# A change to a kernel

A Trainium2 kernel in raw Bass. Each change is traced through the code before it is run; then its result is given, and at the end why.

## The inputs

From the reference program:

~~~python
kernel_name = 'mk_lm_tower_d1_tok_ids256_r4_a0401b'
~~~

The reference program's inputs, by name, type and shape:

~~~text
x: int32 [1, 2048]
L0_tok_emb: float32 [64, 128]
L0_tok_pos: float32 [8, 128]
L0_tok_lw1: float32 [128, 256]
L0_tok_lb1: float32 [256]
L0_tok_lw2: float32 [256, 128]
L0_tok_lb2: float32 [128]
L0_tok_lln_g: float32 [128]
L0_tok_lln_b: float32 [128]
L0_tok_pool_w: float32 [128, 128]
L0_tok_pool_b: float32 [128]
L0_tok_msg_w1: float32 [256, 128]
L0_tok_msg_b1: float32 [128]
L0_tok_msg_w2: float32 [128, 128]
L0_tok_msg_b2: float32 [128]
L0_tok_upd_w1: float32 [256, 128]
L0_tok_upd_b1: float32 [128]
L0_tok_upd_w2: float32 [128, 128]
L0_tok_upd_b2: float32 [128]
L0_tok_mln_g: float32 [128]
L0_tok_mln_b: float32 [128]
L0_tok_bc_w: float32 [128, 128]
L0_tok_bc_b: float32 [128]
L0_tok_fln_g: float32 [128]
L0_tok_fln_b: float32 [128]
L0_tok_head_w: float32 [128, 64]
L0_attn_qkv_w: float32 [64, 192]
L0_attn_qkv_b: float32 [192]
L0_attn_proj_w: float32 [64, 64]
L0_attn_proj_b: float32 [64]
L0_attn_rpb_table: float32 [127, 8]
L0_ffn_W_fx: float32 [64, 512]
L0_ffn_b_fx: float32 [512]
L0_ffn_W_x: float32 [64, 512]
L0_ffn_b_x: float32 [512]
L0_ffn_W_slice: float32 [64, 64]
L0_ffn_b_slice: float32 [64]
L0_ffn_W_q: float32 [64, 64]
L0_ffn_W_k: float32 [64, 64]
L0_ffn_W_v: float32 [64, 64]
L0_ffn_W_out: float32 [512, 64]
L0_ffn_b_out: float32 [64]
L0_ffn_temperature: float32 [1, 8, 1, 1]
~~~

## The kernel

This version passes the check below. Parts that the changes do not touch are left out, as marked.

~~~python
from contextlib import ExitStack
import concourse.bass as bass
from concourse import mybir
ALU = mybir.AluOpType
ACT = mybir.ActivationFunctionType
F32 = mybir.dt.float32
BF16 = mybir.dt.bfloat16
I32 = mybir.dt.int32
AX = mybir.AxisListType
P = 128
T = 2048
V = 64
C = 8
D = 128
N = T // C
PAIRS = C // 2
ROUNDS = 3
DIST = 5
H = 8
DH = V // H
BINS = 127
G = 64
DF = 64
TILES = T // P
SPAN = 512
SPANS = T // SPAN
HG = 4
EPS = 1e-5
RSQRT_SEED = float(0x5F3759DF)
LEFT, RIGHT = 192, -190
BAND = LEFT - RIGHT
STRIP = BAND + P
SHIFT_ROW = 64
PROBS = 6
LAG = 2
VW = DH + 1
FAST_RANGE = -1.0
FAR = 2 * T
Q_PARTS = [0, 0, 0, 1, 1, 2]
K_PARTS = [0, 1, 2, 0, 1, 0]
SLOTS = 6 * DH
ATT_STEPS = SPANS * 2 * TILES
PACKS = {
# ... lines 44 to 53 left out
def segments(span, J):
    x0 = span * SPAN - J * P
    a = min(max(RIGHT - x0, 0), SPAN)
    b = min(max(LEFT - x0, 0), SPAN)
    return [(lo, hi, kind) for lo, hi, kind in ((0, a, 2), (a, b, 0), (b, SPAN, 1)) if hi > lo]
def band(span, J):
    for lo, hi, kind in segments(span, J):
        if kind == 0:
            return lo, hi, span * SPAN - J * P + lo - RIGHT
    return None
def step_order():
    blocks = [range(4 * b, 4 * b + 4) for b in range(SPANS)]
    order = [(0, g, J) for block in blocks for g in range(2) for J in block]
    for c in range(1, SPANS):
        far = [J for J in range(TILES) if not band(c, J)]
        near = [J for J in range(TILES) if band(c, J)]
        js = []
        while far or near:
            js += [q.pop(0) for q in (far, near) if q]
        order += [(c, g, J) for g in range(2) for J in js]
    return order
def tower(nc, ids_dram, line_in, far_in, packs, out):
    with ExitStack() as ctx:
        def sb(name, shape, dt=F32):
            return ctx.enter_context(nc.sbuf_tensor(name, shape, dt))
        pk = {}
        W = {}
# ... lines 81 to 87 left out
        ident = W["ident"]
        wT = sb("wT", [P, 4, T])
# ... lines 90 to 92 left out
        def carve(host, n):
            flat, at = hosts[host]
            hosts[host][1] += n
            return flat[:, at:at + n]
        onehot = carve("wT", C * N).rearrange("p (c n) -> p c n", c=C)
# ... lines 98 to 100 left out
        local = carve("wT", PAIRS * D).rearrange("p (a d) -> p a d", a=PAIRS)
# ... lines 102 to 130 left out
        att = xa
        xT = sb("xT", [P, T])
        ids = xT[:, 0:PAIRS * N].bitcast(I32)
        wn = sb("wn", [P, 4, H * G])
        qk, rest = wn[:, 0:2, :], wn[:, 2:4, :]
        parts = sb("parts", [P, 2, 3, SPAN], BF16)
        squares = sb("squares", [P, P])
# ... lines 138 to 147 left out
        Qs = sb("Qs", [P, 2, H, SPAN], BF16)
        Ks = sb("Ks", [P, SPANS, H, SPAN], BF16)
# ... lines 150 to 155 left out
        wc = sb("wc", [P, H * G])
        vo_fold = sb("vo_fold", [P, H * V])
        qk_fold = [pk["early"][:, 0:4 * P], pk["mlp"][:, 0:4 * P]]
        m8 = sb("m8", [P, 4, H])
        s8 = sb("s8", [P, 4, H])
        z = sb("z", [P, 4, V + 2])
        Pf = prob[:, :, :, :].rearrange("p a b t -> p (a b t)")
# ... lines 163 to 172 left out
        ps = ctx.enter_context(nc.psum_tensor("ps", [P, 8, 512], F32))
        parts_dram = nc.dram_tensor("parts_dram", (SPANS, 3, DH, 2, H, SPAN), BF16, kind="Internal").ap()
        far_dram = nc.dram_tensor("far_dram", (H, P, FAR), F32, kind="Internal").ap()
        line_dram = nc.dram_tensor("line_dram", (H, P, STRIP), F32, kind="Internal").ap()
        names = """early_in ids_in mlp_in msg_in attn_in ffn_in line_in line_out strip_in
        dve_step pool_step z_ok z_T zT_in hid_mm hid_ok local_mm local_ok sel_ok mean_mm mean_ok pool_mm hm_ok
        fold_in fold_mm fold_ok nbr_mm self_mm self_ok pre_ok gel_raw gel_ok upd_mm upd_ok res_mm zn_ok zn_T
        pick_mm pick_ok slice_mm slice_ok vo_mm vo_ok temp_ok line_ok line_exp ends_in ends_mm ends_ok bc_mm comb_ok
# ... lines 181 to 187 left out
        S = {n: ctx.enter_context(nc.semaphore(n)) for n in names}
        class Chain:
            def __init__(self, eng, name):
                self.eng = eng
                self.go_on(name)
            def go_on(self, name):
                self.sem, self.n = S[name], 0
            def __call__(self, ins):
                self.n += 1
                ins.then_inc(self.sem, 1)
                self.eng.wait_ge(self.sem, self.n)
        def bank(b):
            return ps[:, b, :]
# ... lines 201 to 203 left out
        for n, (c, g, J) in enumerate(steps):
            first.setdefault(2 * c + g, n)
            last[2 * c + g] = n
        QKV_AT = [None, 1, 4, 7]
        BASE = [2 * TILES * (c + 1) for c in range(SPANS)]
        block = ctx.enter_context(nc.Block())
        @block.sync
        def _(sp):
            sp.dma_start(pk["early"][:, :], packs["early"]).then_inc(S["early_in"], 16)
            for half in range(2):
                sp.dma_start(ids[half * V:(half + 1) * V, :], ids_dram[half].partition_broadcast(V)
                             ).then_inc(S["ids_in"], 16)
            sp.dma_start(pk["mlp"][:, :], packs["mlp"]).then_inc(S["mlp_in"], 16)
            sp.dma_start(pk["msg"][:, :], packs["msg"]).then_inc(S["msg_in"], 16)
            sp.dma_start(line[:, :], line_in).then_inc(S["line_in"], 16)
            sp.dma_start(pk["attn"][:, :], packs["attn"]).then_inc(S["attn_in"], 16)
            sp.dma_start(pk["ffn"][:, :], packs["ffn"]).then_inc(S["ffn_in"], 16)
            sp.dma_start(pk["small"][:, :], packs["small"]).then_inc(S["ffn_in"], 16)
            sp.dma_start(fxT, packs["fx"]).then_inc(S["fx_in"], 16)
            sp.wait_ge(S["line_exp"], 1)
            sp.dma_start(line_dram, line[:, :].unsqueeze(1).to_broadcast([H, P, STRIP])).then_inc(S["line_out"], 16)
            sp.wait_ge(S["line_out"], 16)
            sp.dma_start(strip[:, :, :], bass.AP(line_dram.tensor, P - 1, [[STRIP - 1, P], [P * STRIP, H], [1, BAND]])
                         ).then_inc(S["strip_in"], 16)
            sp.wait_ge(S["zero_ok"], 3)
            def load_queries(c):
                at = 0
                for part, run in ((0, 3), (1, 2), (2, 1)):
                    sp.dma_start(Qs[at * DH:(at + run) * DH, c % 2, :, :].rearrange("p h t -> p (h t)"),
                                 parts_dram[c, part, :, 0].rearrange("d h t -> d (h t)").unsqueeze(0)
                                 .to_broadcast([run, DH, H * SPAN])).then_inc(S[f"q_in{c}"], 16)
                    at += run
            for c in range(SPANS):
                sp.wait_ge(S["parts_ok"], c + 1)
                for part in range(3):
                    sp.dma_start(parts_dram[c, part].rearrange("d s h t -> (s h) d t"), parts[:, c % 2, part, :]
                                 ).then_inc(S["parts_out"], 16)
                sp.wait_ge(S["parts_out"], 48 * (c + 1))
                at = 0
                for run in (3, 2, 1):
                    sp.dma_start(Ks[at * DH:(at + run) * DH, c, :, :].rearrange("p h t -> p (h t)"),
                                 parts_dram[c, 0:run, :, 1].rearrange("a d h t -> (a d) (h t)")
                                 ).then_inc(S[f"k_in{c}"], 16)
                    at += run
                if c < 2:
                    load_queries(c)
            sp.wait_ge(S["path_ok"], 1)
            is_fast = sp.value_load(fast[0:1, 0:1], min_val=0, max_val=1)
            with sp.If(is_fast != 0):
                for c in range(2, SPANS):
                    sp.wait_ge(S["scores"], (c - 1) * 2 * TILES * 2)
                    load_queries(c)
            with sp.Else():
                for h in range(H):
                    sp.dma_start(far_dram[h], far_in[h:h + 1, :].to_broadcast([P, FAR])).then_inc(S["far_out"], 16)
                for c in range(SPANS):
                    if c >= 2:
                        sp.wait_ge(S["row_done"], (c - 1) * 4 * H + 1)
                        load_queries(c)
            for pr in range(2):
                ts = slice(8 * pr, 8 * pr + 8)
                sp.wait_ge(S["y_done"], pr + 1)
                sp.dma_start(out.rearrange("b (t p) v -> p (b t) v", p=P)[:, ts, :], final[:, ts, :]
                             ).then_inc(S["out_done"], 16)
            sp.wait_ge(S["out_done"], 32)
        @block.gpsimd
        def _(pool):
            nc.gpsimd.memset(Ks[:, :, :, :].rearrange("p c h t -> p (c h t)").bitcast(F32), 0.0).then_inc(S["zero_ok"], 1)
            pool.wait_ge(S["zero_ok"], 1)
            nc.gpsimd.memset(Ks[SHIFT_ROW:SHIFT_ROW + 32, :, :, :], 1.0).then_inc(S["zero_ok"], 1)
            pool.wait_ge(S["zero_ok"], 2)
            nc.gpsimd.memset(Qs[:, :, :, :].rearrange("p b h t -> p (b h t)").bitcast(F32), 0.0
                             ).then_inc(S["zero_ok"], 1)
            nc.gpsimd.memset(xa[:, :, V + 1:P], 0.0).then_inc(S["zero_ok"], 1)
            nc.gpsimd.memset(xa[:, :, V:V + 1], 1.0).then_inc(S["zero_ok"], 1)
            pool.wait_ge(S["attn_in"], 16)
            nc.gpsimd.tensor_tensor(squares[:, :], W["qk_w"], W["qk_w"], ALU.mult).then_inc(S["sq_ok"], 1)
            pool.wait_ge(S["shift_val"], 1)
            for b in range(2):
                nc.gpsimd.tensor_scalar(Qs[SHIFT_ROW:SHIFT_ROW + 32, b, :, :].rearrange("p h t -> p (h t)"),
                                        Ks[SHIFT_ROW:SHIFT_ROW + 32, 0, :, :].rearrange("p h t -> p (h t)"),
                                        shift[SHIFT_ROW:SHIFT_ROW + 32, 5:6], None, ALU.mult).then_inc(S["shift_ok"], 1)
            pool.wait_ge(S["shift_ok"], 2)
            pool.wait_ge(S["ends_ok"], 1)
            pool.wait_ge(S["fold2_ok"], 3)
            for kind in range(2):
                nc.gpsimd.tensor_copy(vals[:, 1 + kind, :, :, DH:VW],
                                      ends[:, kind, :].unsqueeze(1).unsqueeze(3).to_broadcast([P, TILES, H, 1])
                                      ).then_inc(S["vals_ok"], 1)
            for c in range(SPANS):
                pool.wait_ge(S["v_ok"], c + 1)
                for kind in range(2):
                    nc.gpsimd.tensor_tensor(vals[:, 1 + kind, 4 * c:4 * c + 4, :, 0:DH],
                                            vals[:, 0, 4 * c:4 * c + 4, :, 0:DH],
                                            ends[:, kind, :].unsqueeze(1).unsqueeze(3).to_broadcast([P, 4, H, DH]),
                                            ALU.mult).then_inc(S["vals_ok"], 1)
            def divided(k):
                wk = wn[:, k % 4, :].rearrange("p (h g) -> p h g", h=H)
                pool.wait_ge(S["sexp_sum"], k + 1)
                nc.gpsimd.tensor_tensor(wk, wk, s8[:, k % 4, :].unsqueeze(2).to_broadcast([P, H, G]), ALU.mult
                                        ).then_inc(S["w_ok"], 1)
            for k in range(TILES):
                divided(k)
        @block.tensor
        def _(pe):
            mm = nc.tensor.matmul
            tr = nc.tensor.transpose
            pe.wait_ge(S["z_ok"], 1)
            for a in range(PAIRS):
                t = tr(bank(0)[:, a * P:(a + 1) * P], h0[:, a, :], ident)
            t.then_inc(S["z_T"], 1)
            pe.wait_ge(S["mlp_in"], 16)
            pe.wait_ge(S["zT_in"], 1)
            for k in range(2):
                mm(bank(1 + k), W["lw1"][:, k * D:(k + 1) * D], zt, start=True, stop=True).then_inc(S["hid_mm"], 1)
# ... lines 319 to 329 left out
                    t = mm(bank(3)[:, a * D:(a + 1) * D], hid[:, k, a * P:(a + 1) * P], W["lw2"][:, k * D:(k + 1) * D],
                           start=(a == 0 and k == 0), stop=(a == PAIRS - 1 and k == 1), skip_group_check=True)
            t.then_inc(S["local_mm"], 1)
            pe.wait_ge(S["local_ok"], 1)
            pe.wait_ge(S["sel_ok"], 1)
            for c in range(C):
                t = mm(bank(4)[:, 0:N], local[:, c // 2, :], onehot[:, c, :], start=(c == 0), stop=(c == C - 1))
            t.then_inc(S["mean_mm"], 1)
            pe.wait_ge(S["mean_ok"], 1)
            mm(bank(5)[:, 0:N], W["pool_w"], mean_c[:, :], start=True, stop=True).then_inc(S["pool_mm"], 1)
            for r in range(ROUNDS):
# ... lines 341 to 350 left out
                if r == 0:
                    pe.wait_ge(S["ffn_in"], 32)
                    pe.wait_ge(S["fold_ok"], 1)
                    mm(bank(5)[0:DF, :], W["w_vT"], W["w_out"], start=True, stop=True).then_inc(S["vo_mm"], 1)
# ... lines 355 to 372 left out
                    t = mm(bank(2)[:, lo:N], msg_upd[:, :], gel[:, j, lo:N], start=False, stop=(j == DIST - 1),
                           skip_group_check=True)
                t.then_inc(S["upd_mm"], 1)
                pe.wait_ge(S["upd_ok"], r + 1)
                for b in range(2):
                    t = mm(bank(3)[:, b * D:(b + 1) * D], upd_g[:, b * P:(b + 1) * P], W["upd_w2"], start=False,
                           stop=(b == 1), skip_group_check=True)
                t.then_inc(S["res_mm"], 1)
                if r < 2:
                    if r == 0:
                        pe.wait_ge(S["vo_ok"], 1)
                        pe.wait_ge(S["qk2_ok"], 1)
                    else:
                        pe.wait_ge(S["gf_ok"], 2)
# ... lines 387 to 408 left out
                               skip_group_check=True)
                        if h % 4 == 3:
                            t.then_inc(S["fold2_mm"], 1)
                pe.wait_ge(S["zn_ok"], r + 1)
                for b in range(2):
                    t = tr(bank(4)[:, b * P:(b + 1) * P], zn[:, b, :], ident)
                t.then_inc(S["zn_T"], 1)
            pe.wait_ge(S["hm_ok"], ROUNDS + 1)
            mm(bank(0)[:, 0:N], W["bc_w"], hm[:, :], start=True, stop=True).then_inc(S["bc_mm"], 1)
            pe.wait_ge(S["ends_in"], 1)
            mm(bank(4)[:, 0:2 * H], W["ones"][0:H, :], end_diag[:, :], start=True, stop=True).then_inc(S["ends_mm"], 1)
            cT = combT.rearrange("p n c -> p (n c)")
            for k in range(TILES):
                if k % 4 == 0:
                    pe.wait_ge(S["comb_ok"], k // 4 + 1)
                if k >= 4:
                    pe.wait_ge(S["nat_ok"], k - 3)
                mm(bank(k % 4)[:, 0:P + V], cT[:, k * P:(k + 1) * P], head_rhs[:, :], start=True, stop=True
                   ).then_inc(S["head_mm"], 1)
            pe.wait_ge(S["attn_in"], 16)
            pe.wait_ge(S["fold2_ok"], 3)
            def rows_turned(c):
                pe.wait_ge(S["xa_ok"], c + 1)
                if c >= 1:
                    pe.wait_ge(S["v_ok"], c)
                for s in range(4):
                    t = tr(bank(4)[:, s * P:(s + 1) * P], xa[:, 4 * c + s, :], ident)
                t.then_inc(S["x_T"], 1)
            def qkv(c):
                pe.wait_ge(S["xT_ok"], c + 1)
                if c >= 1:
                    pe.wait_ge(S["qk_ok"], 2 * c)
                mm(bank(5), W["qk_w"], xT[:, c * SPAN:(c + 1) * SPAN], start=True, stop=True).then_inc(S["qk_mm"], 1)
                for s in range(4):
                    t = mm(bank(4)[:, s * V:(s + 1) * V], xT[:, (4 * c + s) * P:(4 * c + s + 1) * P], W["v_w"],
                           start=(s == 0), stop=(s == 3), skip_group_check=True)
                t.then_inc(S["v_mm"], 1)
            rows_turned(0)
            qkv(0)
            pe.wait_ge(S["shift_ok"], 2)
            band_total = [0]
            def scores(n, pr):
                c, g, J = steps[n]
                s = 2 * n + pr
                if n == first[2 * c] and pr == 0:
                    pe.wait_ge(S[f"q_in{c}"], 16 * 3)
                if c == 0:
                    pe.wait_ge(S[f"k_in{J // 4}"], 16 * 3)
                if s >= 2:
                    pe.wait_ge(S["exp_done"], s - 1)
                for i in range(2):
                    h = HG * g + 2 * pr + i
                    t = mm(bank(2 * pr + i), Ks[:, J // 4, h, J % 4 * P:(J % 4 + 1) * P], Qs[:, c % 2, h, :],
                           start=True, stop=True)
                t.then_inc(S["scores"], 1)
            def values(n, half):
                c, g, J = steps[n]
                grp = 2 * c + g
# ... lines 467 to 488 left out
            def turn(grp):
                pe.wait_ge(S["osb_ok"], grp + 1)
                for s in range(4):
                    t = tr(bank(6 + grp % 2)[:, s * P:(s + 1) * P], osb[:, grp % 2, s * P:(s + 1) * P], ident)
                t.then_inc(S["att_T"], 1)
            def att_turned(c, b):
                pe.wait_ge(S["att_norm"], 2 * c + 2)
                if c == 0:
                    pe.wait_ge(S["v_ok"], SPANS)
                    pe.wait_ge(S["qk_ok"], 2 * SPANS)
                else:
                    pe.wait_ge(S["wT_ok"], 4 * c)
                    pe.wait_ge(S["z_read"], c)
                for s in range(4):
                    t = tr(bank(b)[:, s * P:(s + 1) * P], att[:, 4 * c + s, :], ident)
                t.then_inc(S["a_T"], 1)
            def projection(c, b):
                pe.wait_ge(S["aT_ok"], c + 1)
                for s in range(4):
                    t = mm(bank(b)[:, s * V:(s + 1) * V], xT[:, (4 * c + s) * P:(4 * c + s + 1) * P], W["proj_w"],
                           start=(s == 0), stop=(s == 3), skip_group_check=True)
                t.then_inc(S["proj_mm"], 1)
            def x2_turned(c, b):
                pe.wait_ge(S["xa2_ok"], c + 1)
                for s in range(4):
                    t = tr(bank(b)[:, s * P:(s + 1) * P], xa[:, 4 * c + s, :], ident)
                t.then_inc(S["x2_T"], 1)
            def slice_logits(k, b, last_read):
                pe.wait_ge(S["x2T_ok"], k // 4 + 1)
                if last_read:
                    pe.wait_ge(S["slog_read"], last_read)
                mm(bank(b), xT[:, k * P:(k + 1) * P], wc[:, :], start=True, stop=True).then_inc(S["slog_mm"], 1)
            def weights_turned(k, b, last_read):
                pe.wait_ge(S["w_ok"], k + 1)
                pe.wait_ge(S["slog_read"], 4 * (k // 4) + 4)
                if last_read:
                    pe.wait_ge(S["wT_ok"], last_read)
                for a in range(4):
                    t = tr(bank(b)[:, a * P:(a + 1) * P], wn[:, k % 4, a * P:(a + 1) * P], ident)
                t.then_inc(S["w_T"], 1)
            def slice_sums(c, b):
                pe.wait_ge(S["wT_ok"], 4 * c + 4 if c < SPANS - 1 else 4 * c)
                for s in range(4):
                    for a in range(4):
                        t = mm(bank(b)[:, a * P:a * P + V + 2], wn[:, s, a * P:(a + 1) * P],
                               xa[:, 4 * c + s, 0:V + 2], start=(s == 0 and a == 0), stop=(s == 3 and a == 3),
                               skip_group_check=True)
                t.then_inc(S["z_mm"], 1)
            work = {}
            def at(n, f, *args):
                work.setdefault(n, []).append((f, args))
# ... lines 540 to 556 left out
            def general(c):
                pe.wait_ge(S[f"q_in{c}"], 16 * 3)
                with pe.Fori(0, H) as h:
                    with pe.Fori(0, 4) as q:
# ... lines 561 to 587 left out
            with pe.Else():
# ... lines 589 to 591 left out
                pe.wait_ge(S["v_ok"], SPANS)
                pe.wait_ge(S["qk_ok"], 2 * SPANS)
                for c in range(SPANS):
                    pe.wait_ge(S[f"k_in{c}"], 16 * 3)
                for c in range(SPANS):
                    if c >= 1:
                        pe.wait_ge(S["wT_ok"], 4 * c)
                        pe.wait_ge(S["z_read"], c)
                    general(c)
# ... lines 601 to 609 left out
            c = SPANS - 1
            att_turned(c, 0)
            projection(c, 1)
            x2_turned(c, 2)
            for s in range(4):
                slice_logits(4 * c + s, 3 + s, 0)
            for s in range(4):
                weights_turned(4 * c + s, (0, 1, 2, 7)[s], 0)
            pe.wait_ge(S["slog_read"], TILES)
            slice_sums(c, 3)
            pe.wait_ge(S["z_div"], 1)
            for a in range(4):
                t = tr(bank(4)[0:V + 2, a * P:(a + 1) * P], z[:, a, :], ident)
            t.then_inc(S["z_T2"], 1)
            pe.wait_ge(S["zT_ok"], 1)
            for h in range(H):
                t = mm(bank(5)[:, h * G:(h + 1) * G], qk_fold[h // 4][:, h % 4 * P:(h % 4 + 1) * P],
                       zT[:, h * G:(h + 1) * G], start=(h == 0), stop=(h == H - 1), skip_group_check=True)
# ... lines 628 to 635 left out
                t = mm(ps[q:q + G, 3, (h // 2) * G:(h // 2 + 1) * G], uT[:, h * G:(h + 1) * G],
                       zT[:, h * G:(h + 1) * G], start=(h < 2), stop=(h >= 6), skip_group_check=True)
            t.then_inc(S["s_mm"], 1)
            pe.wait_ge(S["s_ok"], 1)
            pe.wait_ge(S["wT_ok"], TILES)
            for a in range(4):
                t = tr(bank(7)[0:G, a * P:(a + 1) * P], sa[:, a * G:(a + 1) * G], ident)
# ... lines 643 to 664 left out
        def _(dve):
# ... lines 666 to 684 left out
            def moments(tiles):
                for i, tile in enumerate(tiles):
                    ins = v.bn_stats(st[:, i, :], tile)
                link(ins)
                for i in range(len(tiles)):
                    ins = v.bn_aggr(mv[:, i, :], st[:, i, :])
                link(ins)
            dve.wait_ge(S["early_in"], 16)
            for a in range(PAIRS):
                ins = v.tensor_tensor(pos2[:, a, :], pos2[:, a, :], W["emb2"], ALU.add)
# ... lines 695 to 697 left out
            for a in range(PAIRS):
                ins = v.tensor_scalar(h0[:, a, :], pos2[:, a, :], mv[:, a, 0:1], y[:, a:a + 1], ALU.subtract, ALU.mult)
            ins.then_inc(S["z_ok"], 1)
            link(v.memset(onehot, 0.0))
            dve.wait_ge(S["z_T"], 1)
            v.tensor_scalar(zt, bank(0), W["lln_g"], W["lln_b"], ALU.mult, ALU.add).then_inc(S["zT_in"], 1)
            dve.wait_ge(S["ids_in"], 32)
            idv = ids.rearrange("p (a n) -> p a n", a=PAIRS)
            for half in range(2):
                q = slice(half * V, (half + 1) * V)
                ins = v.tensor_scalar(onehot[q, half:C:2, :], idv[q, :, :], W["vocab_id"][q, :], None, ALU.is_equal)
            ins.then_inc(S["sel_ok"], 1)
            dve.wait_ge(S["mlp_in"], 16)
            for a in range(PAIRS):
                v.tensor_tensor(pos2[:, a, :], pos2[:, a, :], W["lb2b"], ALU.add)
            dve.wait_ge(S["msg_in"], 16)
            v.tensor_scalar(fln_b_wide[:, :], W["ones"], W["fln_b"], None, ALU.mult)
            v.tensor_scalar(gained_head[:, :], W["head_w"], W["fln_g"], None, ALU.mult).then_inc(S["fold_in"], 1)
            v.memset(nbr[:, 0:DIST - 1], 0.0)
            link(v.tensor_copy(head_rhs[:, 0:P], ident))
# ... lines 718 to 725 left out
            dve.wait_ge(S["mean_mm"], 1)
            v.tensor_scalar(mean_c[:, :], bank(4)[:, 0:N], 1.0 / C, None, ALU.mult).then_inc(S["mean_ok"], 1)
            dve.wait_ge(S["pool_mm"], 1)
            v.tensor_scalar(hm[:, :], bank(5)[:, 0:N], W["pool_b"], None, ALU.add).then_inc(S["hm_ok"], 1)
            def softmax_shift():
                dve.wait_ge(S["sq_mm"], 1)
# ... lines 732 to 799 left out
            dve.wait_ge(S["ends_mm"], 1)
            v.tensor_copy(ends[:, :, :].rearrange("p a h -> p (a h)"), bank(4)[:, 0:2 * H]).then_inc(S["ends_ok"], 1)
            dve.wait_ge(S["fold2_ok"], 3)
            v.memset(vals[:, 0, :, :, DH:VW], 1.0)
            def comb_moments(ks):
                for k in ks:
                    dve.wait_ge(S["nat_ok"], k + 1)
                    ins = v.bn_stats(st[:, k, :], nat[:, k, 0:P])
                link(ins)
                for k in ks:
                    ins = v.bn_aggr(mv[:, k, :], st[:, k, :])
                link(ins)
            def first_norm(ks):
                lo, m = ks[0], len(ks)
                y = rsqrt(mv[:, lo:lo + m, 1], m)
                for k in ks:
                    ins = v.scalar_tensor_tensor(out=h1[:, k, :], in0=nat[:, k, P:P + V], scalar=y[:, k - lo:k - lo + 1],
                                                 in1=head_bias[:, :], op0=ALU.mult, op1=ALU.add)
                link(ins)
                moments([h1[:, k, :] for k in ks])
                y = rsqrt(mv[:, 0:m, 1], m)
                for i, k in enumerate(ks):
                    ins = v.tensor_scalar(xa[:, k, 0:V], h1[:, k, :], mv[:, i, 0:1], y[:, i:i + 1], ALU.subtract,
                                          ALU.mult)
                    if k % 4 == 3:
                        ins.then_inc(S["xa_ok"], 1)
            def bf16_parts(c):
                a, r_, pt = qk[:, c % 2, :], rest[:, c % 2, :], parts[:, c % 2, :, :]
                dve.wait_ge(S["qk_ok"], 2 * c + 2)
                link(v.tensor_tensor(r_, a, pt[:, 0, :], ALU.subtract))
                link(v.tensor_copy(pt[:, 1, :], r_))
                v.tensor_tensor(pt[:, 2, :], r_, pt[:, 1, :], ALU.subtract).then_inc(S["parts_ok"], 1)
            comb_moments(range(4))
            first_norm(range(4))
            comb_moments(range(4, TILES))
            bf16_parts(0)
            first_norm(range(4, TILES))
            dve.wait_ge(S["strip_in"], 16)
            def read_out(grp):
                dve.wait_ge(S["pv_done"], last[grp] + 1)
                if grp >= 2:
                    dve.wait_ge(S["att_T"], grp - 1)
                v.tensor_copy(osb[:, grp % 2, :], bank(6 + grp % 2)).then_inc(S["osb_ok"], 1)
            def normalise(grp):
                c, g = grp // 2, grp % 2
                dve.wait_ge(S["att_T"], grp + 1)
                o = bank(6 + grp % 2).rearrange("p (s j r) -> p s j r", s=4, j=HG)
                link(v.reciprocal(rec[:, :, :].unsqueeze(3), o[:, :, :, DH:VW]))
                a = att[:, 4 * c:4 * c + 4, g * HG * DH:(g + 1) * HG * DH]
                v.tensor_tensor(a.rearrange("p s (j d) -> p s j d", j=HG), o[:, :, :, 0:DH],
                                rec[:, :, :].unsqueeze(3).to_broadcast([P, 4, HG, DH]), ALU.mult
                                ).then_inc(S["att_norm"], 1)
            def att_turned(c, b):
                dve.wait_ge(S["a_T"], c + 1)
                v.tensor_copy(xT[:, c * SPAN:(c + 1) * SPAN], bank(b)).then_inc(S["aT_ok"], 1)
            def second_norm(c, b, part):
                if part == 0:
                    dve.wait_ge(S["proj_mm"], c + 1)
# ... lines 858 to 862 left out
                else:
                    for s in range(4):
                        k = 4 * c + s
                        ins = v.tensor_scalar(xa[:, k, 0:V], h1[:, k, :], mv[:, s, 0:1], rs[:, 0, s:s + 1],
                                              ALU.subtract, ALU.mult)
                    ins.then_inc(S["xa2_ok"], 1)
            def x2_turned(c, b):
                dve.wait_ge(S["x2_T"], c + 1)
                v.tensor_copy(xT[:, c * SPAN:(c + 1) * SPAN], bank(b)).then_inc(S["x2T_ok"], 1)
            def slice_max(k, b):
                dve.wait_ge(S["slog_mm"], k + 1)
                s = k % 4
                lg = bank(b).rearrange("p (h g) -> p h g", h=H)
                wk = wn[:, s, :].rearrange("p (h g) -> p h g", h=H)
                link(v.tensor_reduce(m8[:, s, :], lg, AX.X, ALU.max))
                v.tensor_tensor(wk, lg, m8[:, s, :].unsqueeze(2).to_broadcast([P, H, G]), ALU.subtract
                                ).then_inc(S["slog_read"], 1)
            def slice_sum(k):
                s = k % 4
                wk = wn[:, s, :].rearrange("p (h g) -> p h g", h=H)
                dve.wait_ge(S["sexp"], k + 1)
                link(v.tensor_reduce(s8[:, s, :], wk, AX.X, ALU.add))
                v.reciprocal(s8[:, s, :], s8[:, s, :]).then_inc(S["sexp_sum"], 1)
            def weights_turned(k, b):
                dve.wait_ge(S["w_T"], k + 1)
                v.tensor_copy(wT[:, :, k * P:(k + 1) * P], bank(b).rearrange("p (a t) -> p a t", a=4)
                              ).then_inc(S["wT_ok"], 1)
            def sums_read(c, b):
                dve.wait_ge(S["z_mm"], c + 1)
                sums = bank(b).rearrange("p (a d) -> p a d", a=4)[:, :, 0:V + 2]
                if c == 0:
                    ins = v.tensor_copy(z[:, :, :], sums)
                else:
                    ins = v.tensor_tensor(z[:, :, :], z[:, :, :], sums, ALU.add)
                ins.then_inc(S["z_read"], 1)
                dve.wait_ge(S["z_read"], c + 1)
            work = {}
            def at(n, f, *args):
                work.setdefault(n, []).append((f, args))
# ... lines 902 to 1019 left out
        def _(act):
# ... lines 1021 to 1026 left out
            for r in range(ROUNDS):
# ... lines 1028 to 1060 left out
                if r == 2:
                    for i, dst in enumerate([vo_fold[:, :]] + qk_fold):
                        act.wait_ge(S["fold2_mm"], 1 + i)
                        cp(dst, bank(5 + i)).then_inc(S["fold2_ok"], 1)
            act.wait_ge(S["line_ok"], 1)
            a(line[:, :], line[:, :], ACT.Exp).then_inc(S["line_exp"], 1)
            for k in range(TILES):
                act.wait_ge(S["head_mm"], k + 1)
                cp(nat[:, k, :], bank(k % 4)[:, 0:P + V]).then_inc(S["nat_ok"], 1)
            def rows_turned(c):
                act.wait_ge(S["x_T"], c + 1)
                cp(xT[:, c * SPAN:(c + 1) * SPAN], bank(4)).then_inc(S["xT_ok"], 1)
            def qkv(c):
                act.wait_ge(S["qk_mm"], c + 1)
                if c >= 2:
                    act.wait_ge(S["parts_ok"], c - 1)
                    act.wait_ge(S["parts_out"], 48 * (c - 1))
                a(qk[:, c % 2, :], bank(5), ACT.Copy, scale=W["qk_scale"]).then_inc(S["qk_ok"], 1)
                a(parts[:, c % 2, 0, :], bank(5), ACT.Copy, scale=W["qk_scale"]).then_inc(S["qk_ok"], 1)
                act.wait_ge(S["v_mm"], c + 1)
                cp(vals[:, 0, 4 * c:4 * c + 4, :, 0:DH],
                   bank(4)[:, 0:4 * V].rearrange("p (t h d) -> p t h d", t=4, h=H)).then_inc(S["v_ok"], 1)
            rows_turned(0)
            qkv(0)
            def slice_exp(k):
                act.wait_ge(S["slog_read"], k + 1)
                a(wn[:, k % 4, :], wn[:, k % 4, :], ACT.Exp).then_inc(S["sexp"], 1)
            work = {}
            def at(n, f, *args):
                work.setdefault(n, []).append((f, args))
# ... lines 1091 to 1098 left out
            with act.If(is_fast != 0):
                for n in range(ATT_STEPS):
                    for pr in range(2):
                        s = 2 * n + pr
                        act.wait_ge(S["scores"], s + 1)
                        if s >= PROBS:
                            act.wait_ge(S["pv_done"], (s - PROBS) // 2 + 1)
                        a(prob[:, s % PROBS, :, :], ps[:, 2 * pr:2 * pr + 2, :], ACT.Exp).then_inc(S["exp_done"], 1)
                    for f, args in work.get(n, ()):
                        f(*args)
            with act.Else():
# ... lines 1110 to 1114 left out
                for c in range(SPANS):
                    with act.Fori(0, H) as h:
                        with act.Fori(0, 4) as q:
# ... lines 1118 to 1121 left out
                            act.wait_ge(S["row_max_ok"], u + 1)
                            a(row_s, row_s, ACT.Exp, bias=row_max[:, 0:1]).then_inc(S["row_prob"], 1)
                            act.wait_ge(S["row_T"], u + 1)
                            cp(rowT, ps[:, 4:8, :].rearrange("p b t -> p (b t)")).then_inc(S["rowT_ok"], 1)
                    if c < SPANS - 1:
                        for s in range(4):
                            slice_exp(4 * c + s)
            for s in range(4):
                slice_exp(4 * (SPANS - 1) + s)
            for s in range(4):
                k = 4 * (SPANS - 1) + s
                act.wait_ge(S["w_T"], k + 1)
                cp(wT[:, :, k * P:(k + 1) * P], bank((0, 1, 2, 7)[s]).rearrange("p (a t) -> p a t", a=4)
                   ).then_inc(S["wT_ok"], 1)
            act.wait_ge(S["vof_mm"], 1)
            cp(vo, bank(6)[0:G, :]).then_inc(S["vof_ok"], 1)
            act.wait_ge(S["s_max"], 1)
            a(sa, sa, ACT.Exp, scale=DF ** -0.5).then_inc(S["s_exp"], 1)
            for pr in range(2):
                act.wait_ge(S["y_mm"], pr + 1)
                cp(yT[:, pr, :], bank(1 + pr)).then_inc(S["y_ok"], 1)
def _packed(w):
    import numpy as np
    def wide(row, n=P):
        return np.broadcast_to(row.reshape(1, -1), (n, row.size))
    def under(top, row=None):
        full = np.zeros((P, top.shape[1]), top.dtype)
        full[0:top.shape[0]] = top
        if row is not None:
            full[top.shape[0]] = row
        return full
    def halves(m):
        return m.reshape(2, D, -1).transpose(1, 0, 2).reshape(D, -1)
    def col(vec):
        return vec.reshape(-1, D).T
# ... lines 1157 to 1165 left out
    pieces = {
# ... lines 1167 to 1178 left out
        "count_fix": wide(np.tile(fix, DIST)), "ones": np.ones((P, P), np.float32),
# ... lines 1180 to 1183 left out
        "slice2": block2, "b_slice8": under(row_of_zeros, np.tile(w["b_slice"], H)),
# ... lines 1185 to 1197 left out
_NAMES = {n: "L0_tok_" + n for n in (
# ... lines 1199 to 1202 left out
def kernel(**inputs):
# ... lines 1204 to 1208 left out
    ids = np.asarray(inputs["x"]).reshape(N, PAIRS, 2).transpose(2, 1, 0).reshape(2, PAIRS * N)
    arrays = {"in_ids": np.ascontiguousarray(ids), "in_line": line, "in_far": far, **{"in_" + k: a for k, a in packs.items()}}
    aps = {k: nc.dram_tensor(k, a.shape, mybir.dt.from_np(a.dtype), kind="ExternalInput").ap()
           for k, a in arrays.items()}
    out = nc.dram_tensor("out_0", (1, T, V), F32, kind="ExternalOutput").ap()
# ... lines 1214 to 1217 left out
~~~

## The check

Each version is built for the chip and then run in the instruction-level simulator with its race detector on. The run must end, and the outputs must be finite and agree with the reference within bounds. A version can fail by a data race, a semaphore race, a deadlock, NaN or inf, wrong values, a read of memory that it has not written, or a refusal by the build. The simulator fills memory that was never written with NaN and refuses most reads of bytes that still belong to an earlier tile. The race detector takes semaphore waits and drains, with what follows from them, as order. Queue order serves between TensorE's matmuls and transposes, except in the row-tile case below; on another engine it does not order a compute instruction's write after an earlier compute instruction's read, whatever the distance. It also counts as data races, when nothing orders them, two engines on one PSUM bank and 32-partition quadrant, reads included; two matmuls from different row tiles of one tiling mode into one bank and quadrant; and two Pool instructions in which different Q7 cores both read or both write the same 16 partitions, the cores being counted from each operand's start partition. A wait on an engine's compute instruction covers its earlier compute instructions. Most reads of SBUF or PSUM bytes last written under another tensor's name are refused, padding included.

## Change 1, to the kernel above

~~~diff
--- before.py
+++ after.py
@@ -26,6 +26,7 @@
 SPANS = T // SPAN
 HG = 4
 EPS = 1e-5
+WARM = [50, 8, 6, 5, 0, 16, 6, 5, 8, 20, 70, 36, 5, 20, 5, 12]
 RSQRT_SEED = float(0x5F3759DF)
 LEFT, RIGHT = 192, -190
 BAND = LEFT - RIGHT
@@ -34,7 +35,7 @@
 PROBS = 6
 LAG = 2
 VW = DH + 1
-FAST_RANGE = -1.0
+FAST_RANGE = 40.0
 FAR = 2 * T
 Q_PARTS = [0, 0, 0, 1, 1, 2]
 K_PARTS = [0, 1, 2, 0, 1, 0]
@@ -131,6 +132,7 @@
         att = xa
         xT = sb("xT", [P, T])
         ids = xT[:, 0:PAIRS * N].bitcast(I32)
+        is_token = xT[:, PAIRS * N:2 * PAIRS * N].rearrange("p (a n) -> p a n", a=PAIRS)
         wn = sb("wn", [P, 4, H * G])
         qk, rest = wn[:, 0:2, :], wn[:, 2:4, :]
         parts = sb("parts", [P, 2, 3, SPAN], BF16)
@@ -156,7 +158,7 @@
         wc = sb("wc", [P, H * G])
         vo_fold = sb("vo_fold", [P, H * V])
         qk_fold = [pk["early"][:, 0:4 * P], pk["mlp"][:, 0:4 * P]]
-        m8 = sb("m8", [P, 4, H])
+        m8 = sb("m8", [P, 4, H + 1])
         s8 = sb("s8", [P, 4, H])
         z = sb("z", [P, 4, V + 2])
         Pf = prob[:, :, :, :].rearrange("p a b t -> p (a b t)")
@@ -174,7 +176,7 @@
         parts_dram = nc.dram_tensor("parts_dram", (SPANS, 3, DH, 2, H, SPAN), BF16, kind="Internal").ap()
         far_dram = nc.dram_tensor("far_dram", (H, P, FAR), F32, kind="Internal").ap()
         line_dram = nc.dram_tensor("line_dram", (H, P, STRIP), F32, kind="Internal").ap()
-        names = """early_in ids_in mlp_in msg_in attn_in ffn_in line_in line_out strip_in
+        names = """hot_zero token_ok mid_ok parts_out1 parts_out2 early_in ids_in mlp_in msg_in attn_in ffn_in line_in line_out strip_in
         dve_step pool_step z_ok z_T zT_in hid_mm hid_ok local_mm local_ok sel_ok mean_mm mean_ok pool_mm hm_ok
         fold_in fold_mm fold_ok nbr_mm self_mm self_ok pre_ok gel_raw gel_ok upd_mm upd_ok res_mm zn_ok zn_T
         pick_mm pick_ok slice_mm slice_ok vo_mm vo_ok temp_ok line_ok line_exp ends_in ends_mm ends_ok bc_mm comb_ok
@@ -204,6 +206,7 @@
         for n, (c, g, J) in enumerate(steps):
             first.setdefault(2 * c + g, n)
             last[2 * c + g] = n
+        BY_HEAD = (TILES - 3, TILES - 1)
         QKV_AT = [None, 1, 4, 7]
         BASE = [2 * TILES * (c + 1) for c in range(SPANS)]
         block = ctx.enter_context(nc.Block())
@@ -226,27 +229,33 @@
             sp.dma_start(strip[:, :, :], bass.AP(line_dram.tensor, P - 1, [[STRIP - 1, P], [P * STRIP, H], [1, BAND]])
                          ).then_inc(S["strip_in"], 16)
             sp.wait_ge(S["zero_ok"], 3)
+            Q_RUNS = [(0, 0, 3), (1, 3, 2), (2, 5, 1)]
+            K_RUNS = [(0, 3), (3, 2), (5, 1)]
+            outs = [S["parts_out"], S["parts_out1"], S["parts_out2"]]
+            def load_query_part(c, part, slot, run):
+                sp.dma_start(Qs[slot * DH:(slot + run) * DH, c % 2, :, :].rearrange("p h t -> p (h t)"),
+                             parts_dram[c, part, :, 0].rearrange("d h t -> d (h t)").unsqueeze(0)
+                             .to_broadcast([run, DH, H * SPAN])).then_inc(S[f"q_in{c}"], 16)
             def load_queries(c):
-                at = 0
-                for part, run in ((0, 3), (1, 2), (2, 1)):
-                    sp.dma_start(Qs[at * DH:(at + run) * DH, c % 2, :, :].rearrange("p h t -> p (h t)"),
-                                 parts_dram[c, part, :, 0].rearrange("d h t -> d (h t)").unsqueeze(0)
-                                 .to_broadcast([run, DH, H * SPAN])).then_inc(S[f"q_in{c}"], 16)
-                    at += run
+                for part, slot, run in Q_RUNS:
+                    load_query_part(c, part, slot, run)
             for c in range(SPANS):
-                sp.wait_ge(S["parts_ok"], c + 1)
+                for part, made in enumerate((("qk_ok", 2), ("mid_ok", 1), ("parts_ok", 1))):
+                    sp.wait_ge(S[made[0]], made[1] * (c + 1))
+                    sp.dma_start(parts_dram[c, part].rearrange("d s h t -> (s h) d t"), parts[:, c % 2, part, :]
+                                 ).then_inc(outs[part], 16)
+                if c < 2:
+                    for part, slot, run in Q_RUNS[0:2]:
+                        sp.wait_ge(outs[part], 16 * (c + 1))
+                        load_query_part(c, part, slot, run)
                 for part in range(3):
-                    sp.dma_start(parts_dram[c, part].rearrange("d s h t -> (s h) d t"), parts[:, c % 2, part, :]
-                                 ).then_inc(S["parts_out"], 16)
-                sp.wait_ge(S["parts_out"], 48 * (c + 1))
-                at = 0
-                for run in (3, 2, 1):
-                    sp.dma_start(Ks[at * DH:(at + run) * DH, c, :, :].rearrange("p h t -> p (h t)"),
+                    sp.wait_ge(outs[part], 16 * (c + 1))
+                for slot, run in K_RUNS:
+                    sp.dma_start(Ks[slot * DH:(slot + run) * DH, c, :, :].rearrange("p h t -> p (h t)"),
                                  parts_dram[c, 0:run, :, 1].rearrange("a d h t -> (a d) (h t)")
                                  ).then_inc(S[f"k_in{c}"], 16)
-                    at += run
                 if c < 2:
-                    load_queries(c)
+                    load_query_part(c, *Q_RUNS[2])
             sp.wait_ge(S["path_ok"], 1)
             is_fast = sp.value_load(fast[0:1, 0:1], min_val=0, max_val=1)
             with sp.If(is_fast != 0):
@@ -268,10 +277,17 @@
             sp.wait_ge(S["out_done"], 32)
         @block.gpsimd
         def _(pool):
+            nc.gpsimd.memset(onehot, 0.0).then_inc(S["hot_zero"], 1)
+            pool.wait_ge(S["hot_zero"], 1)
             nc.gpsimd.memset(Ks[:, :, :, :].rearrange("p c h t -> p (c h t)").bitcast(F32), 0.0).then_inc(S["zero_ok"], 1)
             pool.wait_ge(S["zero_ok"], 1)
             nc.gpsimd.memset(Ks[SHIFT_ROW:SHIFT_ROW + 32, :, :, :], 1.0).then_inc(S["zero_ok"], 1)
             pool.wait_ge(S["zero_ok"], 2)
+            pool.wait_ge(S["token_ok"], 1)
+            for half in range(2):
+                q = slice(half * V, (half + 1) * V)
+                nc.gpsimd.tensor_copy(onehot[q, half:C:2, :], is_token[q, :, :]).then_inc(S["sel_ok"], 1)
+            pool.wait_ge(S["sel_ok"], 2)
             nc.gpsimd.memset(Qs[:, :, :, :].rearrange("p b h t -> p (b h t)").bitcast(F32), 0.0
                              ).then_inc(S["zero_ok"], 1)
             nc.gpsimd.memset(xa[:, :, V + 1:P], 0.0).then_inc(S["zero_ok"], 1)
@@ -308,10 +324,16 @@
         def _(pe):
             mm = nc.tensor.matmul
             tr = nc.tensor.transpose
+            def keep_clock(b, n):
+                for _ in range(n):
+                    mm(bank(b)[:, 0:P], ident, ident, start=True, stop=True)
+            pe.wait_ge(S["early_in"], 16)
+            keep_clock(7, WARM[0])
             pe.wait_ge(S["z_ok"], 1)
             for a in range(PAIRS):
                 t = tr(bank(0)[:, a * P:(a + 1) * P], h0[:, a, :], ident)
             t.then_inc(S["z_T"], 1)
+            keep_clock(7, WARM[1])
             pe.wait_ge(S["mlp_in"], 16)
             pe.wait_ge(S["zT_in"], 1)
             for k in range(2):
@@ -330,10 +352,11 @@
                     t = mm(bank(3)[:, a * D:(a + 1) * D], hid[:, k, a * P:(a + 1) * P], W["lw2"][:, k * D:(k + 1) * D],
                            start=(a == 0 and k == 0), stop=(a == PAIRS - 1 and k == 1), skip_group_check=True)
             t.then_inc(S["local_mm"], 1)
+            keep_clock(7, WARM[2])
             pe.wait_ge(S["local_ok"], 1)
-            pe.wait_ge(S["sel_ok"], 1)
-            for c in range(C):
-                t = mm(bank(4)[:, 0:N], local[:, c // 2, :], onehot[:, c, :], start=(c == 0), stop=(c == C - 1))
+            pe.wait_ge(S["token_ok"], 1)
+            for a in range(PAIRS):
+                t = mm(bank(4)[:, 0:N], local[:, a, :], is_token[:, a, :], start=(a == 0), stop=(a == PAIRS - 1))
             t.then_inc(S["mean_mm"], 1)
             pe.wait_ge(S["mean_ok"], 1)
             mm(bank(5)[:, 0:N], W["pool_w"], mean_c[:, :], start=True, stop=True).then_inc(S["pool_mm"], 1)
@@ -373,6 +396,7 @@
                     t = mm(bank(2)[:, lo:N], msg_upd[:, :], gel[:, j, lo:N], start=False, stop=(j == DIST - 1),
                            skip_group_check=True)
                 t.then_inc(S["upd_mm"], 1)
+                keep_clock(1, WARM[3])
                 pe.wait_ge(S["upd_ok"], r + 1)
                 for b in range(2):
                     t = mm(bank(3)[:, b * D:(b + 1) * D], upd_g[:, b * P:(b + 1) * P], W["upd_w2"], start=False,
@@ -380,6 +404,7 @@
                 t.then_inc(S["res_mm"], 1)
                 if r < 2:
                     if r == 0:
+                        pe.wait_ge(S["sel_ok"], 2)
                         pe.wait_ge(S["vo_ok"], 1)
                         pe.wait_ge(S["qk2_ok"], 1)
                     else:
@@ -409,15 +434,18 @@
                                skip_group_check=True)
                         if h % 4 == 3:
                             t.then_inc(S["fold2_mm"], 1)
+                keep_clock(1, WARM[4 + r])
                 pe.wait_ge(S["zn_ok"], r + 1)
                 for b in range(2):
                     t = tr(bank(4)[:, b * P:(b + 1) * P], zn[:, b, :], ident)
                 t.then_inc(S["zn_T"], 1)
+                keep_clock(1, WARM[7])
             pe.wait_ge(S["hm_ok"], ROUNDS + 1)
             mm(bank(0)[:, 0:N], W["bc_w"], hm[:, :], start=True, stop=True).then_inc(S["bc_mm"], 1)
             pe.wait_ge(S["ends_in"], 1)
             mm(bank(4)[:, 0:2 * H], W["ones"][0:H, :], end_diag[:, :], start=True, stop=True).then_inc(S["ends_mm"], 1)
             cT = combT.rearrange("p n c -> p (n c)")
+            keep_clock(1, WARM[8])
             for k in range(TILES):
                 if k % 4 == 0:
                     pe.wait_ge(S["comb_ok"], k // 4 + 1)
@@ -427,6 +455,7 @@
                    ).then_inc(S["head_mm"], 1)
             pe.wait_ge(S["attn_in"], 16)
             pe.wait_ge(S["fold2_ok"], 3)
+            pe.wait_ge(S["ends_ok"], 1)
             def rows_turned(c):
                 pe.wait_ge(S["xa_ok"], c + 1)
                 if c >= 1:
@@ -443,8 +472,10 @@
                     t = mm(bank(4)[:, s * V:(s + 1) * V], xT[:, (4 * c + s) * P:(4 * c + s + 1) * P], W["v_w"],
                            start=(s == 0), stop=(s == 3), skip_group_check=True)
                 t.then_inc(S["v_mm"], 1)
+            keep_clock(4, WARM[9])
             rows_turned(0)
             qkv(0)
+            keep_clock(7, WARM[10])
             pe.wait_ge(S["shift_ok"], 2)
             band_total = [0]
             def scores(n, pr):
@@ -529,6 +560,7 @@
             def slice_sums(c, b):
                 pe.wait_ge(S["wT_ok"], 4 * c + 4 if c < SPANS - 1 else 4 * c)
                 for s in range(4):
+                    pe.wait_ge(S["w_ok"], 4 * c + s + 1)
                     for a in range(4):
                         t = mm(bank(b)[:, a * P:a * P + V + 2], wn[:, s, a * P:(a + 1) * P],
                                xa[:, 4 * c + s, 0:V + 2], start=(s == 0 and a == 0), stop=(s == 3 and a == 3),
@@ -610,17 +642,21 @@
             c = SPANS - 1
             att_turned(c, 0)
             projection(c, 1)
+            keep_clock(7, WARM[11])
             x2_turned(c, 2)
+            keep_clock(7, WARM[12])
             for s in range(4):
                 slice_logits(4 * c + s, 3 + s, 0)
-            for s in range(4):
-                weights_turned(4 * c + s, (0, 1, 2, 7)[s], 0)
+            keep_clock(7, WARM[13])
             pe.wait_ge(S["slog_read"], TILES)
             slice_sums(c, 3)
+            weights_turned(4 * c, 0, 0)
+            weights_turned(4 * c + 1, 1, 0)
             pe.wait_ge(S["z_div"], 1)
             for a in range(4):
                 t = tr(bank(4)[0:V + 2, a * P:(a + 1) * P], z[:, a, :], ident)
             t.then_inc(S["z_T2"], 1)
+            weights_turned(4 * c + 2, 2, 0)
             pe.wait_ge(S["zT_ok"], 1)
             for h in range(H):
                 t = mm(bank(5)[:, h * G:(h + 1) * G], qk_fold[h // 4][:, h % 4 * P:(h % 4 + 1) * P],
@@ -636,6 +672,8 @@
                 t = mm(ps[q:q + G, 3, (h // 2) * G:(h // 2 + 1) * G], uT[:, h * G:(h + 1) * G],
                        zT[:, h * G:(h + 1) * G], start=(h < 2), stop=(h >= 6), skip_group_check=True)
             t.then_inc(S["s_mm"], 1)
+            weights_turned(4 * c + 3, 7, 0)
+            keep_clock(6, WARM[15])
             pe.wait_ge(S["s_ok"], 1)
             pe.wait_ge(S["wT_ok"], TILES)
             for a in range(4):
@@ -698,15 +736,11 @@
             for a in range(PAIRS):
                 ins = v.tensor_scalar(h0[:, a, :], pos2[:, a, :], mv[:, a, 0:1], y[:, a:a + 1], ALU.subtract, ALU.mult)
             ins.then_inc(S["z_ok"], 1)
-            link(v.memset(onehot, 0.0))
             dve.wait_ge(S["z_T"], 1)
             v.tensor_scalar(zt, bank(0), W["lln_g"], W["lln_b"], ALU.mult, ALU.add).then_inc(S["zT_in"], 1)
             dve.wait_ge(S["ids_in"], 32)
-            idv = ids.rearrange("p (a n) -> p a n", a=PAIRS)
-            for half in range(2):
-                q = slice(half * V, (half + 1) * V)
-                ins = v.tensor_scalar(onehot[q, half:C:2, :], idv[q, :, :], W["vocab_id"][q, :], None, ALU.is_equal)
-            ins.then_inc(S["sel_ok"], 1)
+            v.tensor_scalar(is_token, ids.rearrange("p (a n) -> p a n", a=PAIRS), W["vocab_id"], None, ALU.is_equal
+                            ).then_inc(S["token_ok"], 1)
             dve.wait_ge(S["mlp_in"], 16)
             for a in range(PAIRS):
                 v.tensor_tensor(pos2[:, a, :], pos2[:, a, :], W["lb2b"], ALU.add)
@@ -827,7 +861,8 @@
                 a, r_, pt = qk[:, c % 2, :], rest[:, c % 2, :], parts[:, c % 2, :, :]
                 dve.wait_ge(S["qk_ok"], 2 * c + 2)
                 link(v.tensor_tensor(r_, a, pt[:, 0, :], ALU.subtract))
-                link(v.tensor_copy(pt[:, 1, :], r_))
+                v.tensor_copy(pt[:, 1, :], r_).then_inc(S["mid_ok"], 1)
+                dve.wait_ge(S["mid_ok"], c + 1)
                 v.tensor_tensor(pt[:, 2, :], r_, pt[:, 1, :], ALU.subtract).then_inc(S["parts_ok"], 1)
             comb_moments(range(4))
             first_norm(range(4))
@@ -874,9 +909,12 @@
                 s = k % 4
                 lg = bank(b).rearrange("p (h g) -> p h g", h=H)
                 wk = wn[:, s, :].rearrange("p (h g) -> p h g", h=H)
-                link(v.tensor_reduce(m8[:, s, :], lg, AX.X, ALU.max))
-                v.tensor_tensor(wk, lg, m8[:, s, :].unsqueeze(2).to_broadcast([P, H, G]), ALU.subtract
-                                ).then_inc(S["slog_read"], 1)
+                link(v.tensor_reduce(m8[:, s, 0:H], lg, AX.X, ALU.max, negate=True))
+                if k in BY_HEAD:
+                    v.memset(m8[:, s, H:H + 1], 0.0).then_inc(S["slog_read"], 1)
+                else:
+                    v.tensor_tensor(wk, lg, m8[:, s, 0:H].unsqueeze(2).to_broadcast([P, H, G]), ALU.add
+                                    ).then_inc(S["slog_read"], 1)
             def slice_sum(k):
                 s = k % 4
                 wk = wn[:, s, :].rearrange("p (h g) -> p h g", h=H)
@@ -1074,7 +1112,8 @@
                 act.wait_ge(S["qk_mm"], c + 1)
                 if c >= 2:
                     act.wait_ge(S["parts_ok"], c - 1)
-                    act.wait_ge(S["parts_out"], 48 * (c - 1))
+                    for name in ("parts_out", "parts_out1", "parts_out2"):
+                        act.wait_ge(S[name], 16 * (c - 1))
                 a(qk[:, c % 2, :], bank(5), ACT.Copy, scale=W["qk_scale"]).then_inc(S["qk_ok"], 1)
                 a(parts[:, c % 2, 0, :], bank(5), ACT.Copy, scale=W["qk_scale"]).then_inc(S["qk_ok"], 1)
                 act.wait_ge(S["v_mm"], c + 1)
@@ -1084,6 +1123,13 @@
             qkv(0)
             def slice_exp(k):
                 act.wait_ge(S["slog_read"], k + 1)
+                if k in BY_HEAD:
+                    lg = bank(3 + k % 4)
+                    for h in range(H):
+                        ins = a(wn[:, k % 4, h * G:(h + 1) * G], lg[:, h * G:(h + 1) * G], ACT.Exp,
+                                bias=m8[:, k % 4, h:h + 1])
+                    ins.then_inc(S["sexp"], 1)
+                    return
                 a(wn[:, k % 4, :], wn[:, k % 4, :], ACT.Exp).then_inc(S["sexp"], 1)
             work = {}
             def at(n, f, *args):
@@ -1128,13 +1174,14 @@
                             slice_exp(4 * c + s)
             for s in range(4):
                 slice_exp(4 * (SPANS - 1) + s)
-            for s in range(4):
-                k = 4 * (SPANS - 1) + s
+            def weights_turned(k, b):
                 act.wait_ge(S["w_T"], k + 1)
-                cp(wT[:, :, k * P:(k + 1) * P], bank((0, 1, 2, 7)[s]).rearrange("p (a t) -> p a t", a=4)
-                   ).then_inc(S["wT_ok"], 1)
+                cp(wT[:, :, k * P:(k + 1) * P], bank(b).rearrange("p (a t) -> p a t", a=4)).then_inc(S["wT_ok"], 1)
+            for s in range(3):
+                weights_turned(4 * (SPANS - 1) + s, s)
             act.wait_ge(S["vof_mm"], 1)
             cp(vo, bank(6)[0:G, :]).then_inc(S["vof_ok"], 1)
+            weights_turned(TILES - 1, 7)
             act.wait_ge(S["s_max"], 1)
             a(sa, sa, ACT.Exp, scale=DF ** -0.5).then_inc(S["s_exp"], 1)
             for pr in range(2):
~~~

### Trace

1. Diff in order.
 - WARM; FAST_RANGE -1 to 40.
 - `is_token` = xT columns 1024:2048; m8 gains a column; five semaphores; BY_HEAD = (13, 15).
 - Sync: each part is stored on its own semaphore, with two query loads (c < 2) between the stores and the K loads.
 - Pool: zeroes `onehot`, then copies `is_token` into it.
 - PE: dummy matmuls on banks 7, 1, 4 and 6; the mean matmul reads `is_token`; `sel_ok` moves; `ends_ok` and `w_ok` waits are added; the last `weights_turned` calls move.
 - DVE: one `is_equal`; `mid_ok`; negated maximum, with k=13 and 15 left to ACT.
 - ACT: three `parts_out` waits, per-head exp, reordered copies.

2. Is `is_token` equivalent and safe? PAIRS*N = 4*256 = 1024, so ids take 0:1024 and the new view 1024:2048, inside T=2048. Formerly slots 2a and 2a+1 held the two partition halves, both multiplied by `local[:, a, :]`; their sum is `is_token[:, a, :]`. PE and Pool wait `token_ok`. ACT overwrites these columns at rows_turned(2), after `x_T` reaches 3. PE passed `sel_ok` 2 in round 0, so Pool's reads are finished by then.

3. Does removing the DVE memset link expose `pos2`? The h0 operations read `pos2`, and it is later written by the `lb2b` add. PE waits `z_ok`, signals `z_T`, and DVE waits `z_T` before that write. The order survives.

4. Pool: the zeroing is closed by `hot_zero` 1. The copies touch partitions 0-63 and 64-127, with no shared 16-partition group. `sel_ok` 2 precedes the Qs memset, and the Ks memset on 64:96 is closed by `zero_ok` 2. Sync's `zero_ok` 3 now depends on `token_ok`, which needs only input DMAs and early DVE work. No cycle appears.

5. Parts, c=0: `qk_ok` 2 covers part 0, `mid_ok` 1 part 1, `parts_ok` 1 part 2. Each store has its own semaphore and is waited to 16 before its data is loaded. At c=3 the waits are 8, 4, 4 and then 64. ACT at c=2 waits 16 on each, at c=3 32. `q_in0` and `q_in1` still receive 48. The Trainium skill's DMA page says a later DMA can fill an earlier one's count on a shared semaphore; here each store is waited before the next on that semaphore is issued.

6. The fast path may now be taken. For c=2 Sync waits `scores` 64, all of chunk 0's 32 steps times 2, before replacing Qs slot 0; c=3 waits 128. The `values` body and the rest of the scheduled work are partly left out.

7. Early dummy matmuls: they stand behind the added `early_in` wait, and `ident` was already read by PE after a chain needing only `early_in`, so it is loaded. Bank 7 has no printed reader there. Bank 4 before rows_turned(0) was read by the DVE `ends` copy; the added `ends_ok` wait closes it. DVE reaches that copy without needing the head matmuls. The 70 on bank 7 follow `fold2_ok` 3, which covers ACT's read. Bank 1's readers within the rounds are not printed.

8. Late bank 7: group 7 is normalised from bank 7 and raises `att_norm` to 8 on the fast path. `att_turned(3, 0)` waits 8 before WARM[11]. Closed.

9. Heads k=13 and k=15: logits lie in banks 4 and 6, matching `3 + k % 4`. DVE's negated maximum is linked before the memset raises `slog_read`, so ACT gets a written bias and no DVE read remains in that bank. exp(logit - max) is unchanged. `slice_sums` waits `w_ok` 13, 14, 15, 16. `w_ok` 16 follows ACT's per-head reads through `sexp`, DVE and Pool, so later PE writes to banks 4 and 6 are safe from those reads.

10. Do the reordered copies deadlock? PE gives w_T for 12, 13, 14, then the unseen `vof_mm`, then 15. ACT copies 12, 13, 14, waits `vof_mm`, copies vo, then copies 15. In the old order PE waited `s_ok`, which needs ACT's `s_exp` after the vo copy, so `vof_mm` must precede the `s_ok` wait. It lies in lines 628 to 635, before tile 15's transposes. No cycle.

11. `keep_clock(6, WARM[15])` writes bank 6, columns 0:128, all four quadrants, 12 times. ACT reads that bank in `cp(vo, bank(6)[0:G, :])` and signals `vof_ok`. What orders this read before the dummy write? After vof, PE does the score matmuls, then `weights_turned(15, 7, 0)`, whose waits are `w_ok` 16 and `slog_read` 16. Both were met before vof was computed. The waits `s_ok` and `wT_ok` 16, which would cover the vo copy through ACT, stand after the dummy matmuls.

12. Could a left-out line close step 11? Lines 628 to 635 must hold the increment of the bank 5 group, the vof matmuls with their increment, a wait for uT, and the head of the score loop. That nearly fills eight lines. A `vof_ok` wait there cannot be excluded, but before the change nothing ahead of the final use of vo needed one. The wait for uT gives no order over ACT: ACT's printed tail has no uT copy. PE queue order covers only PE. The PSUM page of the Trainium skill says a TensorE write with a ScalarE access in one bank and quadrant collides, other columns included.

13. Weighing: tokens, parts, head maxima and the reordered copies close. Bank 6 is open on the printed lines: PE's dummy write can meet ACT's vo read, and could also replace values before they are copied. The detector would report the missing order first. The forecast is a data race on PSUM bank 6, qualified by the unseen lines.

Verdict before the run: it fails with a data race (chance of passing: 36 in 100).

### Result

The version failed with a data race.

~~~text
PsumBankConflict: PSUM bank conflict (core 0): Activation READ(ps) and the earlier PE WRITE(ps) both use PSUM bank 6, partitions 0-31, and nothing orders them: the earlier instruction is PE instruction #2458 and engine Activation is only synchronized with PE instructions through #2443.
Prior Instruction I-4478 :  PE Matmult out=[dt.float32@ps_set+3072:[[4096, 128], [1, 128]]] in=[dt.float32@pack_early_set+658:[[786, 128], [1, 128]], dt.float32@pack_early_set+658:[[786, 128], [1, 128]]] start_tensor_calc=True stop_tensor_calc=True tile_size=(128, 128) tile_position=(0, 0) 
Current Instruction I-7394 : ACT TensorCopy wait:S[vof_mm]>=1 out=[dt.float32@prob_set+1024:[[6144, 64], [1, 512]]] in=[dt.float32@ps_set+3072:[[4096, 64], [1, 512]]]  update:S[vof_ok]++1
~~~

## Trying a fix

Step 11 found this fault. Instruction I-4478, PE #2458, is a dummy write to bank 6 (`ps_set+3072`); I-7394 is ACT's `vo` copy, synchronized with PE only through #2443. The repair makes `keep_clock(6, WARM[15])` wait for that read's own `vof_ok`.

~~~diff
--- before.py
+++ after.py
@@ -674,4 +674,5 @@
             t.then_inc(S["s_mm"], 1)
             weights_turned(4 * c + 3, 7, 0)
+            pe.wait_ge(S["vof_ok"], 1)
             keep_clock(6, WARM[15])
             pe.wait_ge(S["s_ok"], 1)
~~~

`vof_ok` rises when the bank 6 read completes, so all twelve dummy writes follow it. ACT needs only `vof_mm` and tiles 12 to 14 before that copy, all issued earlier by PE, so no cycle appears. Tile 15's `w_T` also precedes the wait. The earlier per-head read of bank 6 is closed by `w_ok` 16. The remaining risk is a fault in left-out tail lines or wrong values. Chance of passing: 88 in 100.

The patched version passed the check.

The pass confirms that ordering the `vo` read before the dummies is enough for the check; the patched version was not run on a chip. It cures the fault and keeps all 12 matmuls, giving up their overlap with the copy. The forecast's "needs only `vof_mm` and tiles 12 to 14" omits ACT's `slog_read` waits up to 16, already passed by PE. The place of `vof_mm` rests on left-out lines.

## Why change 1 failed

The check decides the case: two engines may use one PSUM bank and quadrant only in a fixed order, and other columns of the bank give no exemption. Before the change, no printed PE line wrote bank 6 between the score matmuls and the `s_ok` wait.

A chip would be exposed too (not run). The PSUM page of the Trainium skill says a TensorE write that meets a ScalarE access in one bank and quadrant at the same time raises `PSUM_COLLISION`, and that colliding readers mostly get wrong data. Here the dummies' columns 0:128 are also among those that the `vo` copy reads.

The trace in hindsight. Steps 11 and 12 decided it.

Step 4 is false where it says that `token_ok` "needs only input DMAs and early DVE work"; DVE also waits for `z_T`, which PE raises after its transposes. There is still no cycle, since those transposes need only `early_in` and `z_ok`. Step 2 is inexact: `rows_turned(2)` on ACT overwrites only columns 1024:1536 of `xT`, and `rows_turned(3)` overwrites 1536:2048. Both come after the reads of `is_token`.

Steps 10 and 12 placed `vof_mm` and a possible `vof_ok` wait in left-out lines. The result settles that no such wait orders bank 6 before the dummies. The patched version also leaves no checker fault in the unseen bank 1 readers of step 7 or, if the run took it, in the partly unseen fast path of step 6.

To carry over. When filler matmuls are added to keep the PE clock up, list what other engines read or write in the chosen PSUM bank and quadrants. A PE wait that covers each earlier access, directly or through other engines, must stand before the filler, and each later access must be ordered after the filler.
